# Layer 1 fused loop: the first layer norm's normalise step on ScalarE is placed in the following trip, with the TensorE waits for the shared small PSUM bank adapted

A Trainium2 kernel in raw Bass, reviewed for correctness before it was run.

## The reference

~~~python
import numpy as np
import jax
import jax.numpy as jnp
def _softmax(x, axis=-1):
    return jax.nn.softmax(x, axis=axis)
def _gelu(x):
    return jax.nn.gelu(x, approximate=True)
def _silu(x):
    return jax.nn.silu(x)
def _sigmoid(x):
    return jax.nn.sigmoid(x)
def _layernorm(x, axis=-1, eps=1e-05):
    m = jnp.mean(x, axis=axis, keepdims=True)
    v = jnp.var(x, axis=axis, keepdims=True)
    return (x - m) / jnp.sqrt(v + eps)
def _scatter_add(tgt, idx, src, axis=0):
    return tgt.at[idx].add(src)
def _segment_sum(src, seg, n):
    return jax.ops.segment_sum(src, seg, n)
kernel_name = 'mk_adj_ffn_d2_adj_r2_75583d'
def setup_inputs(seed: int=0):
    np.random.seed(seed)
    _w = jnp.asarray
    def _rec_inputs():
        import jax
        import jax.numpy as jnp
        _gk = jax.random.key(seed)
        x = -8.015e-05 + 0.9999 * jax.random.normal(jax.random.fold_in(_gk, 1), (128, 128, 128), jnp.float32)
        _a = jax.random.bernoulli(jax.random.fold_in(_gk, 2), 0.125, (128, 128, 128))
        _a = jnp.logical_or(_a, jnp.swapaxes(_a, -1, -2))
        _a = jnp.logical_or(_a, jnp.eye(128, dtype=bool))
        _af = _a.astype(jnp.float32)
        _af = _af * jax.random.uniform(jax.random.fold_in(_gk, 3), (128, 128, 128), jnp.float32, 0.05, 0.999837)
        adj = _af
        _nm = jnp.ones((128, 128), dtype=bool)
        nodemask = jnp.where(_nm, 1.0, 0.0).astype(jnp.float32)
        return (x, adj, nodemask)
    x, adj, nodemask = _rec_inputs()
    def _L0_gnn_setup():
        import jax, jax.numpy as jnp
        import numpy as np
        GROUPS = [list(range(25)), [0, 1, 2, 3, 4, 5, 6, 7, 8], [0, 9, 10, 11, 12, 13, 14], [6, 7, 8, 12, 13, 14], [3, 4, 5, 9, 10, 11]]
        B, N, D_IN, D_HID = (4096, 25, 128, 256)
        def _graph_conv(x, adj, W, b):
            n = adj.shape[-1]
            A = adj + jnp.eye(n, dtype=adj.dtype)
            deg = jnp.sum(A, axis=-1)
            deg_safe = jnp.where(deg == 0, 1.0, deg)
            dinv = jnp.where(deg == 0, 0.0, deg_safe ** (-0.5))
            norm_adj = dinv[:, :, None] * A * dinv[:, None, :]
            support = jnp.einsum('bnd,de->bne', x, W)
            out = jnp.einsum('bnm,bme->bne', norm_adj, support) + b
            return jax.nn.relu(out)
        key = jax.random.key(seed)
        ks = jax.random.split(key, 7)
        s1 = float(np.sqrt(6.0 / (D_IN + D_HID)))
        s2 = float(np.sqrt(6.0 / (D_HID + D_IN)))
        return {'x': jax.random.normal(ks[0], (B, N, D_IN), dtype=jnp.float32), 'adj': jax.random.uniform(ks[1], (B, N, N), dtype=jnp.float32), 'W1': jax.random.uniform(ks[2], (5, D_IN, D_HID), jnp.float32, -s1, s1), 'b1': jnp.zeros((5, D_HID), dtype=jnp.float32), 'W2': jax.random.uniform(ks[3], (5, D_HID, D_IN), jnp.float32, -s2, s2), 'b2': jnp.zeros((5, D_IN), dtype=jnp.float32), 'fusion_w': jnp.ones((5,), dtype=jnp.float32)}
    _L0_gnn_all = _L0_gnn_setup()
    _L0_gnn_in = {k: v for k, v in _L0_gnn_all.items() if k in ('W1', 'b1', 'W2', 'b2', 'fusion_w')}
    del _L0_gnn_all
    def _L0_ffn_setup():
        import jax, jax.numpy as jnp
        import numpy as np
        B, S, D, H, E, K = (8, 4096, 128, 512, 8, 2)
        key = jax.random.key(seed)
        ks = jax.random.split(key, 7)
        s_in = 1.0 / np.sqrt(D)
        s_hid = 1.0 / np.sqrt(H)
        return {'x': jax.random.normal(ks[0], (B, S, D), dtype=jnp.float32), 'Wg': jax.random.uniform(ks[1], (E, D), jnp.float32, -s_in, s_in), 'bg': jax.random.uniform(ks[2], (E,), jnp.float32, -s_in, s_in), 'W1': jax.random.uniform(ks[3], (E, H, D), jnp.float32, -s_in, s_in), 'b1': jax.random.uniform(ks[4], (E, H), jnp.float32, -s_in, s_in), 'W2': jax.random.uniform(ks[5], (E, D, H), jnp.float32, -s_hid, s_hid), 'b2': jax.random.uniform(ks[6], (E, D), jnp.float32, -s_hid, s_hid)}
    _L0_ffn_all = _L0_ffn_setup()
    _L0_ffn_in = {k: v for k, v in _L0_ffn_all.items() if k in ('Wg', 'bg', 'W1', 'b1', 'W2', 'b2')}
    del _L0_ffn_all
    def _L1_gnn_setup():
        import jax, jax.numpy as jnp
        import numpy as np
        EPS = 1e-08
        key = jax.random.key(seed)
        kH, kA, kW = jax.random.split(key, 3)
        B, N, IN, OUT = (32, 256, 128, 128)
        H = jax.random.normal(kH, (B, N, IN), dtype=jnp.float32)
        A = jax.random.uniform(kA, (B, N, N), dtype=jnp.float32)
        mask = jnp.ones((B, N), dtype=jnp.float32)
        W = jax.random.normal(kW, (OUT, IN), dtype=jnp.float32) * (1.0 / np.sqrt(IN))
        b = jnp.zeros((OUT,), dtype=jnp.float32)
        return {'H': H, 'A': A, 'mask': mask, 'W': W, 'b': b}
    _L1_gnn_all = _L1_gnn_setup()
    _L1_gnn_in = {k: v for k, v in _L1_gnn_all.items() if k in ('W', 'b')}
    del _L1_gnn_all
    def _L1_ffn_setup():
        import jax, jax.numpy as jnp
        import numpy as np
        B, A = (2048, 8)
        IN, OUT = (128, 128)
        SH1, SH2 = (128, 128)
        EH1, EH2 = (128, 64)
        E, TOPK = (4, 2)
        def _shared_mlp(x, W1, b1, W2, b2, W3, b3):
            h = jax.nn.relu(x @ W1 + b1)
            h = jax.nn.relu(h @ W2 + b2)
            return h @ W3 + b3
        def _experts_mlp(x, eW1, eb1, eW2, eb2, eW3, eb3):
            h = jax.nn.relu(jnp.einsum('baf,efh->ebah', x, eW1) + eb1[:, None, None, :])
            h = jax.nn.relu(jnp.einsum('ebah,ehg->ebag', h, eW2) + eb2[:, None, None, :])
            o = jnp.einsum('ebag,ego->ebao', h, eW3) + eb3[:, None, None, :]
            return jnp.moveaxis(o, 0, -1)
        key = jax.random.key(seed)
        ks = jax.random.split(key, 16)
        s = 0.05
        return {'x': jax.random.normal(ks[0], (B, A, IN), jnp.float32), 'sW1': jax.random.normal(ks[1], (IN, SH1), jnp.float32) * s, 'sb1': jnp.zeros((SH1,), jnp.float32), 'sW2': jax.random.normal(ks[2], (SH1, SH2), jnp.float32) * s, 'sb2': jnp.zeros((SH2,), jnp.float32), 'sW3': jax.random.normal(ks[3], (SH2, OUT), jnp.float32) * s, 'sb3': jnp.zeros((OUT,), jnp.float32), 'eW1': jax.random.normal(ks[4], (E, IN, EH1), jnp.float32) * s, 'eb1': jnp.zeros((E, EH1), jnp.float32), 'eW2': jax.random.normal(ks[5], (E, EH1, EH2), jnp.float32) * s, 'eb2': jnp.zeros((E, EH2), jnp.float32), 'eW3': jax.random.normal(ks[6], (E, EH2, OUT), jnp.float32) * s, 'eb3': jnp.zeros((E, OUT), jnp.float32), 'gW': jax.random.normal(ks[7], (IN, E), jnp.float32) * s, 'gb': jnp.zeros((E,), jnp.float32)}
    _L1_ffn_all = _L1_ffn_setup()
    _L1_ffn_in = {k: v for k, v in _L1_ffn_all.items() if k in ('sW1', 'sb1', 'sW2', 'sb2', 'sW3', 'sb3', 'eW1', 'eb1', 'eW2', 'eb2', 'eW3', 'eb3', 'gW', 'gb')}
    del _L1_ffn_all
    return {'x': x, 'adj': adj, 'nodemask': nodemask, 'L0_gnn_W1': _L0_gnn_in['W1'], 'L0_gnn_b1': _L0_gnn_in['b1'], 'L0_gnn_W2': _L0_gnn_in['W2'], 'L0_gnn_b2': _L0_gnn_in['b2'], 'L0_gnn_fusion_w': _L0_gnn_in['fusion_w'], 'L0_ffn_Wg': _L0_ffn_in['Wg'], 'L0_ffn_bg': _L0_ffn_in['bg'], 'L0_ffn_W1': _L0_ffn_in['W1'], 'L0_ffn_b1': _L0_ffn_in['b1'], 'L0_ffn_W2': _L0_ffn_in['W2'], 'L0_ffn_b2': _L0_ffn_in['b2'], 'L1_gnn_W': _L1_gnn_in['W'], 'L1_gnn_b': _L1_gnn_in['b'], 'L1_ffn_sW1': _L1_ffn_in['sW1'], 'L1_ffn_sb1': _L1_ffn_in['sb1'], 'L1_ffn_sW2': _L1_ffn_in['sW2'], 'L1_ffn_sb2': _L1_ffn_in['sb2'], 'L1_ffn_sW3': _L1_ffn_in['sW3'], 'L1_ffn_sb3': _L1_ffn_in['sb3'], 'L1_ffn_eW1': _L1_ffn_in['eW1'], 'L1_ffn_eb1': _L1_ffn_in['eb1'], 'L1_ffn_eW2': _L1_ffn_in['eW2'], 'L1_ffn_eb2': _L1_ffn_in['eb2'], 'L1_ffn_eW3': _L1_ffn_in['eW3'], 'L1_ffn_eb3': _L1_ffn_in['eb3'], 'L1_ffn_gW': _L1_ffn_in['gW'], 'L1_ffn_gb': _L1_ffn_in['gb']}
def reference(x, adj, nodemask, L0_gnn_W1, L0_gnn_b1, L0_gnn_W2, L0_gnn_b2, L0_gnn_fusion_w, L0_ffn_Wg, L0_ffn_bg, L0_ffn_W1, L0_ffn_b1, L0_ffn_W2, L0_ffn_b2, L1_gnn_W, L1_gnn_b, L1_ffn_sW1, L1_ffn_sb1, L1_ffn_sW2, L1_ffn_sb2, L1_ffn_sW3, L1_ffn_sb3, L1_ffn_eW1, L1_ffn_eb1, L1_ffn_eW2, L1_ffn_eb2, L1_ffn_eW3, L1_ffn_eb3, L1_ffn_gW, L1_ffn_gb):
    import jax
    import jax.numpy as jnp
    def _L0_gnn_ref(x, adj, W1, b1, W2, b2, fusion_w):
        import jax, jax.numpy as jnp
        import numpy as np
        GROUPS = [list(range(25)), [0, 1, 2, 3, 4, 5, 6, 7, 8], [0, 9, 10, 11, 12, 13, 14], [6, 7, 8, 12, 13, 14], [3, 4, 5, 9, 10, 11]]
        B, N, D_IN, D_HID = (4096, 25, 128, 256)
        def _graph_conv(x, adj, W, b):
            n = adj.shape[-1]
            A = adj + jnp.eye(n, dtype=adj.dtype)
            deg = jnp.sum(A, axis=-1)
            deg_safe = jnp.where(deg == 0, 1.0, deg)
            dinv = jnp.where(deg == 0, 0.0, deg_safe ** (-0.5))
            norm_adj = dinv[:, :, None] * A * dinv[:, None, :]
            support = jnp.einsum('bnd,de->bne', x, W)
            out = jnp.einsum('bnm,bme->bne', norm_adj, support) + b
            return jax.nn.relu(out)
        norm_w = jax.nn.softmax(fusion_w)
        fused = jnp.zeros_like(x)
        for g, idx_list in enumerate(GROUPS):
            idx = jnp.asarray(idx_list)
            x_g = x[:, idx, :]
            adj_g = adj[:, idx][:, :, idx]
            h = _graph_conv(x_g, adj_g, W1[g], b1[g])
            out_g = _graph_conv(h, adj_g, W2[g], b2[g])
            fused = fused.at[:, idx, :].add(norm_w[g] * out_g)
        return fused
    def _L0_ffn_ref(x, Wg, bg, W1, b1, W2, b2):
        import jax, jax.numpy as jnp
        import numpy as np
        B, S, D, H, E, K = (8, 4096, 128, 512, 8, 2)
        gate_scores = jnp.einsum('bsd,ed->bse', x, Wg) + bg
        topk_scores, topk_idx = jax.lax.top_k(gate_scores, K)
        topk_probs = jax.nn.softmax(topk_scores, axis=-1)
        combine = jnp.sum(topk_probs[..., None] * jax.nn.one_hot(topk_idx, E, dtype=x.dtype), axis=-2)
        out = jnp.zeros_like(x)
        for e in range(E):
            h = jax.nn.relu(jnp.einsum('bsd,hd->bsh', x, W1[e]) + b1[e])
            y = jnp.einsum('bsh,dh->bsd', h, W2[e]) + b2[e]
            out = out + combine[..., e:e + 1] * y
        return out
    def _L1_gnn_ref(H, A, mask, W, b):
        import jax, jax.numpy as jnp
        import numpy as np
        EPS = 1e-08
        N = A.shape[-1]
        A_hat = A + jnp.eye(N, dtype=A.dtype)
        deg = A_hat.sum(axis=-1)
        dis = (deg + EPS) ** (-0.5)
        A_norm = dis[:, :, None] * A_hat * dis[:, None, :]
        H_lin = jnp.einsum('bni,oi->bno', H, W) + b
        out = jnp.einsum('bnm,bmo->bno', A_norm, H_lin)
        out = out * mask[:, :, None]
        return jax.nn.relu(out)
    def _L1_ffn_ref(x, sW1, sb1, sW2, sb2, sW3, sb3, eW1, eb1, eW2, eb2, eW3, eb3, gW, gb):
        import jax, jax.numpy as jnp
        import numpy as np
        B, A = (2048, 8)
        IN, OUT = (128, 128)
        SH1, SH2 = (128, 128)
        EH1, EH2 = (128, 64)
        E, TOPK = (4, 2)
        def _shared_mlp(x, W1, b1, W2, b2, W3, b3):
            h = jax.nn.relu(x @ W1 + b1)
            h = jax.nn.relu(h @ W2 + b2)
            return h @ W3 + b3
        def _experts_mlp(x, eW1, eb1, eW2, eb2, eW3, eb3):
            h = jax.nn.relu(jnp.einsum('baf,efh->ebah', x, eW1) + eb1[:, None, None, :])
            h = jax.nn.relu(jnp.einsum('ebah,ehg->ebag', h, eW2) + eb2[:, None, None, :])
            o = jnp.einsum('ebag,ego->ebao', h, eW3) + eb3[:, None, None, :]
            return jnp.moveaxis(o, 0, -1)
        all_out = _experts_mlp(x, eW1, eb1, eW2, eb2, eW3, eb3)
        shared = _shared_mlp(x, sW1, sb1, sW2, sb2, sW3, sb3)
        gates = jax.nn.softmax(x @ gW + gb, axis=-1)
        topv, topi = jax.lax.top_k(gates, TOPK)
        topw = jax.nn.softmax(topv, axis=-1)
        sel = jnp.take_along_axis(all_out, topi[:, :, None, :], axis=-1)
        gated = jnp.sum(sel * topw[:, :, None, :], axis=-1)
        return shared + gated
    x = x + _L0_gnn_ref(_layernorm(x, axis=-1), adj, L0_gnn_W1, L0_gnn_b1, L0_gnn_W2, L0_gnn_b2, L0_gnn_fusion_w)
    x = x + _L0_ffn_ref(_layernorm(x, axis=-1), L0_ffn_Wg, L0_ffn_bg, L0_ffn_W1, L0_ffn_b1, L0_ffn_W2, L0_ffn_b2)
    x = x + _L1_gnn_ref(_layernorm(x, axis=-1), adj, nodemask, L1_gnn_W, L1_gnn_b)
    x = x + _L1_ffn_ref(_layernorm(x, axis=-1), L1_ffn_sW1, L1_ffn_sb1, L1_ffn_sW2, L1_ffn_sb2, L1_ffn_sW3, L1_ffn_sb3, L1_ffn_eW1, L1_ffn_eb1, L1_ffn_eW2, L1_ffn_eb2, L1_ffn_eW3, L1_ffn_eb3, L1_ffn_gW, L1_ffn_gb)
    return x
_drawn_inputs = setup_inputs
def setup_inputs(seed=0):
    import zlib
    import numpy as np
    out = dict(_drawn_inputs(seed))
    spreads = {'L0_gnn_b1': (0.0, 0.78),
     'L0_gnn_b2': (0.0, 0.595),
     'L0_gnn_fusion_w': (1.0, 0.6),
     'L1_gnn_b': (0.0, 0.1),
     'L1_ffn_sb1': (0.0, 0.583),
     'L1_ffn_sb2': (0.0, 0.1),
     'L1_ffn_sb3': (0.0, 0.1),
     'L1_ffn_eb1': (0.0, 0.8),
     'L1_ffn_eb2': (0.0, 0.469),
     'L1_ffn_eb3': (0.0, 0.1),
     'L1_ffn_gb': (0.0, 0.351)}
    factors = {'L0_ffn_b1': 3.538, 'L0_ffn_b2': 2.67}
    for name, (base, spread) in spreads.items():
        noise = np.random.default_rng([zlib.crc32(name.encode()), seed]).standard_normal(out[name].shape)
        drawn = base * np.exp(spread * noise) if base else spread * noise
        out[name] = jnp.asarray(drawn.astype(out[name].dtype))
    for name, factor in factors.items():
        out[name] = (out[name] * factor).astype(out[name].dtype)
    return out
~~~

## The kernel before

This version passed the check below.

Parts that the change does not touch are left out, as marked.

~~~python
import numpy as np
import concourse.bass as bass
from concourse import mybir
from contextlib import ExitStack
F32 = mybir.dt.float32
F16 = mybir.dt.float16
F32R = mybir.dt.float32r
I32 = mybir.dt.int32
ALU = mybir.AluOpType
ACT = mybir.ActivationFunctionType
AX = mybir.AxisListType
P = 128
B = 128
N = P
D = P
R = 4
W = R * P
GROUPS = [list(range(25)), [0, 1, 2, 3, 4, 5, 6, 7, 8], [0, 9, 10, 11, 12, 13, 14], [6, 7, 8, 12, 13, 14],
          [3, 4, 5, 9, 10, 11]]
GN = [len(g) for g in GROUPS]
GPT = [P // n for n in GN]
GB = [-(-(-(-B // k)) // R) for k in GPT]
GOFF = [sum(GN[:g]) for g in range(len(GROUPS))]
GR = sum(GN)
NGB = sum(GB)
GHID = 256
E0 = 8
H0 = 512
HC = H0 // P
TILE = 512
NT = (2 * B * N + E0 * (TILE - 1)) // TILE
NTP = NT + NT % 2
TB = 8
NCOL = NTP * R
WW = HC * P + HC * D
EW = WW + HC + 2
E1 = 4
KV = 97
GWID = GHID + 2 * D + 2 + D
BIG = -3.0e38
# ... lines 41 to 68 left out
CF_W = CF_J + NTP
CH_U, CH_1, CH_I, CH_H = 0, P, 2 * P, 3 * P
CH_W = 3 * P + NCOL
def build(nc, x_tok, x_grp, a_grp, w_grp, fus, wg, bg, w_exp, a_t, w_gcn, b_gcn, mask_t,
          w_s, b_s, e_w1, e_w2, e_w3, b_e, b_out, gw, gb, cf_d, ch_d, sel_d, selp_d, out):
    xln_d = nc.dram_tensor("xln_scratch", (B * N, D), F32, kind="Internal").ap()
    y_d = nc.dram_tensor("expert_rows_scratch", (NTP * TILE, D), F32, kind="Internal").ap()
    c_d = [nc.dram_tensor(f"group_rows_scratch{g}", (GB[g] * R * GPT[g] * GN[g], D), F32, kind="Internal").ap()
           for g in range(len(GROUPS))]
    top = ExitStack()
    with top:
        def alloc(ctx, name, shape, dt=F32):
            return ctx.enter_context(nc.sbuf_tensor(name, shape, dt))
        def bank(ctx, name, shape, dt=F32):
            return ctx.enter_context(nc.psum_tensor(name, shape, dt))
        def sem(name):
            return top.enter_context(nc.semaphore(name))
# ... lines 86 to 122 left out
        with ExitStack() as ctx:
# ... lines 124 to 185 left out
            with nc.Block() as block:
# ... lines 187 to 220 left out
                def _(pool):
# ... lines 222 to 224 left out
                    plus = ident.unsqueeze(1).to_broadcast([P, R, P])
                    def body(i, p, first, middle, back):
                        j = i + p
                        if first:
                            pool.wait_ge(loaded[p], 16 * i + 32)
                            if middle:
                                pool.wait_ge(y_done, j)
                            nc.gpsimd.tensor_tensor(ag[p][:, :, :], ar[p][:, :, :], plus, ALU.add)\
# ... lines 233 to 242 left out
                def _(act):
# ... lines 244 to 246 left out
                    nc.scalar.activation(fe[:, :], fe[:, :], ACT.Exp).then_inc(fus_exp, 1)
                    def body(i, p, first, middle, back):
                        j = i + p
                        q = 1 - p
                        if middle:
                            act.wait_ge(t_done, j)
                            nc.scalar.activation(yt[:, :], p_t[:, :, :].rearrange("p r d -> p (r d)"), ACT.Copy)\
# ... lines 254 to 265 left out
                def _(pe):
                    def body(i, p, first, middle, back):
                        j = i + p
                        q = 1 - p
                        if middle:
                            pe.wait_ge(xs_ready, j)
                            for k in range(R):
# ... lines 273 to 283 left out
                        if first:
# ... lines 285 to 288 left out
                            last.then_inc(deg_done, 1)
                        if middle:
                            pe.wait_ge(ys_ready, j)
                            for k in range(R):
                                last = nc.tensor.transpose(p_t[:, k, :], ys[:, k, :], ident)
                            last.then_inc(t_done, 1)
                        if back:
# ... lines 296 to 301 left out
                            last.then_inc(o_done, 1)
                        if middle:
                            pe.wait_ge(w_loaded[q], 8 * i + 16 if p else 8 * i)
                            pe.wait_ge(yt_ready, j)
# ... lines 306 to 312 left out
                def _(dve):
# ... lines 314 to 330 left out
                    dve.sem_inc(os_ready, 1)
                    def body(i, p, first, middle, back):
                        j = i + p
                        q = 1 - p
                        if first:
# ... lines 336 to 338 left out
                            last.then_inc(stat_s, 1)
                        if middle:
                            dve.wait_ge(y_done, j)
                            nc.vector.tensor_tensor(ys[:, :, :], p_y[:, :, :],
# ... lines 343 to 357 left out
                        if first:
# ... lines 359 to 364 left out
                            nc.vector.tensor_scalar(nz[p][:, :], nz[p][:, :], -1.0, 1.0, ALU.mult, ALU.add)\
                              .then_inc(dinv_s, 1)
                        if middle:
                            dve.wait_ge(w_loaded[q], 8 * i + 16 if p else 8 * i)
                            if back:
# ... lines 370 to 400 left out
        with ExitStack() as ctx:
            RG = 2 * R
            NB = B // RG
# ... lines 404 to 424 left out
            root_done = sem("r_root_done")
            nb_ready = sem("r_nb_ready")
            xl_ready = sem("r_xl_ready")
            t_done = sem("r_t_done")
# ... lines 429 to 432 left out
            with nc.Block() as block:
# ... lines 434 to 471 left out
                def _(act):
                    def body(i, p, first, second, third, last_):
                        j = i + p
                        if third:
                            act.wait_ge(stored[p], 8 * i - 15)
                            act.wait_ge(nb_ready, j - 1)
                            act.sem_inc(passed, 1)
                            for k in range(RG):
# ... lines 480 to 521 left out
                def _(dve):
# ... lines 523 to 526 left out
                    def body(i, p, first, second, third, last_):
# ... lines 528 to 530 left out
                        if third:
                            dve.wait_ge(root_done, j - 1)
                            nc.vector.scalar_tensor_tensor(nb[p][:, :], mv[p][:, :, 0], -1.0, root[p][:, :],
                                                           ALU.mult, ALU.mult).then_inc(nb_ready, 1)
                        if second:
                            rows = xtok[:, bass.ds(RG * b, RG), :]
# ... lines 537 to 784 left out
        NC = 13
# ... lines 786 to 1014 left out
        with ExitStack() as ctx:
            NB = B // R
# ... lines 1017 to 1025 left out
            root = [alloc(ctx, f"root_l{k}", [P, 2 * R]) for k in range(2)]
            rd = alloc(ctx, "rd", [P, R])
            nb = [alloc(ctx, f"nb{k}", [P, R]) for k in range(2)]
            dm = alloc(ctx, "dm", [P, R])
# ... lines 1030 to 1039 left out
            cws = alloc(ctx, "cws", [P, P // (R * E1), R, E1], F32R)
            cwt = alloc(ctx, "cwt", [KV, P], F32R)
            outx = [alloc(ctx, f"outx{p}", [P, R, D]) for p in range(2)]
            sm = [alloc(ctx, f"sm{k}", [P, R, E1]) for k in range(6)]
            sv = [alloc(ctx, f"sv{k}", [P, R]) for k in range(8)]
            p_h = [bank(ctx, f"p_lh{k}", [P, W]) for k in range(2)]
            p_t = bank(ctx, "p_lt", [P, R, D])
            p_hl = bank(ctx, "p_hl", [P, R, D])
            p_ag = bank(ctx, "p_ag", [P, R, D])
            p_sm = bank(ctx, "p_sm", [P, 512])
            p_cb = bank(ctx, "p_cb", [P, R, D])
            p_out = bank(ctx, "p_out", [P, R, D])
            LG, CT = 16, P
            flat = lambda t: t[:, :, :].rearrange("p r d -> p (r d)")
            set_ = sem("l_set")
            v_s = sem("l_v_s")
            cw_s = sem("l_cw_s")
            a_loaded = pair("l_a_loaded")
            gathered = pair("l_gathered")
            idx_ready = sem("l_idx_ready")
            a_ready = sem("l_a_ready")
            x2_ready = sem("l_x2_ready")
            deg_done = sem("l_deg_done")
            pre_ready = [sem(f"l_pre_ready{k}") for k in range(2)]
            root_done = [sem(f"l_root_done{k}") for k in range(2)]
            nb_ready = [sem(f"l_nb_ready{k}") for k in range(2)]
            ln = [sem(f"l_norm_steps{k}") for k in range(2)]
            x3_ready = sem("l_x3_ready")
            rd_ready = sem("l_rd_ready")
            weigh = sem("l_weigh_steps")
            sx = sem("l_router_steps")
            xn_ready = [sem(f"l_xn_ready{k}") for k in range(2)]
            t3_done = sem("l_t3_done")
            t4_done = sem("l_t4_done")
            x3t_ready = sem("l_x3t_ready")
            x4t_ready = sem("l_x4t_ready")
            hl_done = sem("l_hl_done")
            gg_ready = sem("l_gg_ready")
            ag_done = sem("l_ag_done")
            gr_ready = sem("l_gr_ready")
            lg_done = sem("l_lg_done")
            d_ready = sem("l_d_ready")
            exp_done = sem("l_exp_done")
            cw_ready = sem("l_cw_ready")
            ct_done = sem("l_ct_done")
            cwt_ready = sem("l_cwt_ready")
            cb_done = sem("l_cb_done")
            h_done = sem("l_h_done")
            h_ready = sem("l_h_ready")
            rc_ready = sem("l_rc_ready")
            out_done = sem("l_out_done")
            out_ready = sem("l_out_ready")
            stored = pair("l_stored")
            SX = 17
            with nc.Block() as block:
                @block.sync
                def _(sp):
                    def load(j, p):
                        sp.dma_start(at[p][:, :, :], a_t[:, bass.ds(R * j, R), :]).then_inc(a_loaded[p], 16)
                    def store(j, p):
                        sp.wait_ge(out_ready, j + 2)
                        sp.dma_start(out.rearrange("b n d -> n b d")[:, bass.ds(R * j, R), :], outx[p][:, :, :])\
                          .then_inc(stored[p], 16)
                    load(0, 0)
                    load(1, 1)
                    for j in range(2, 4):
                        sp.wait_ge(ag_done, j - 1)
                        load(j, j % 2)
                    with sp.Fori(0, NB - 5, 2) as i:
                        for p in range(2):
                            sp.wait_ge(ag_done, i + p + 3)
                            load(i + p + 4, p)
                            store(i + p, p)
                    for j in range(NB - 4, NB):
                        store(j, j % 2)
                    for p in range(2):
                        sp.wait_ge(stored[p], 8 * NB + 1)
                @block.gpsimd
                def _(pool):
                    def gather(j, p):
                        nc.gpsimd.tensor_copy(idx[p][:, :, :], pos_i[:, :, bass.ds(R * j, R)]).then_inc(idx_ready, 1)
                        pool.wait_ge(idx_ready, j + 1)
                        pool.sem_inc(passed, 1)
                        for c in range(2):
                            for k in range(R):
                                pool.indirect_dma_start(
                                    out=yg[p][:, c, k, :], out_offset=None, in_=y_d,
                                    in_offset=bass.IndirectOffsetOnAxis(ap=idx[p][:, c, k:k + 1], axis=0))\
                                    .then_inc(gathered[p], 16)
                    def plus_one(j, p, n):
                        pool.wait_ge(a_loaded[p], n)
                        nc.gpsimd.tensor_tensor(at[p][:, :, :], at[p][:, :, :],
                                                ident.unsqueeze(1).to_broadcast([P, R, P]), ALU.add)\
                          .then_inc(a_ready, 1)
                    def roots(n, k):
                        pool.wait_ge(pre_ready[k], n)
                        w = (2 - k) * R
                        nc.gpsimd.tensor_tensor(root[k][:, 0:w], pre[k][:, 0:w], mhalf[:, 0:w], ALU.pow)\
                          .then_inc(root_done[k], 1)
                    gather(0, 0)
                    plus_one(0, 0, 16)
                    gather(1, 1)
                    plus_one(1, 1, 16)
                    roots(1, 0)
                    pool.wait_ge(x2_ready, 2)
                    gather(2, 0)
                    with pool.Fori(1, NB - 4, 2) as i:
                        for p in range(2):
                            j = i + p
                            plus_one(j + 1, p, 8 * i + 24)
                            roots(j, 1)
                            roots(j + 1, 0)
                            pool.wait_ge(x2_ready, 2 * j + 2)
                            gather(j + 2, 1 - p)
                    plus_one(NB - 2, 0, 8 * NB)
                    roots(NB - 3, 1)
                    roots(NB - 2, 0)
                    pool.wait_ge(x2_ready, 2 * (NB - 3) + 2)
                    gather(NB - 1, 1)
                    plus_one(NB - 1, 1, 8 * NB)
                    for j in (NB - 2, NB - 1):
                        roots(j, 1)
                        roots(j + 1, 0)
                    roots(NB, 1)
                @block.scalar
                def _(act):
                    act.sem_inc(stored[0], 1)
                    act.sem_inc(stored[1], 1)
                    act.wait_ge(set_, 2)
                    def relu(c, u, dst, bias):
                        act.wait_ge(h_done, 8 * c + u + 1)
                        nc.scalar.activation(dst, p_h[u % 2][:, :], ACT.Relu, bias=bias).then_inc(h_ready, 1)
                    def normalise(j, k, scale):
                        act.wait_ge(nb_ready[k], j + 1)
                        act.sem_inc(passed, 1)
                        for r in range(R):
                            last = nc.scalar.activation(
                                xn[k][:, r, :], xtok[:, bass.ds(R * j + r, 1), :].rearrange("p a d -> p (a d)"),
                                ACT.Identity, scale=scale[:, r:r + 1], bias=nb[k][:, r:r + 1])
                        last.then_inc(xn_ready[k], 1)
                    def body(i, p, first, middle, back, final):
                        j = i + p
                        if back:
                            act.wait_ge(t4_done, j - 1)
                            nc.scalar.activation(x4t[:, :], flat(p_ag), ACT.Copy).then_inc(x4t_ready, 1)
                        if final:
                            act.wait_ge(ct_done, j - 2)
                            nc.scalar.activation(cwt[0:3 * R * E1, :], p_sm[0:3 * R * E1, CT:CT + P], ACT.Copy)\
                              .then_inc(cwt_ready, 1)
                        if middle:
                            act.wait_ge(t3_done, j)
                            nc.scalar.activation(x3t[:, :], flat(p_t), ACT.Copy).then_inc(x3t_ready, 1)
                        if back:
                            act.wait_ge(d_ready, 2 * j - 3)
                            nc.scalar.activation(sm[1][:, :, :], sm[1][:, :, :], ACT.Exp).then_inc(exp_done, 1)
                            relu(j - 2, 0, he[0][:, :], be[:, 0:1])
                            relu(j - 2, 1, he[1][:, :], be[:, 1:2])
                        if middle:
                            act.wait_ge(ag_done, j)
                            for k in range(R):
                                last = nc.scalar.activation(gr[:, k, :], p_ag[:, k, :], ACT.Relu, scale=dm[:, k:k + 1])
                            last.then_inc(gr_ready, 1)
                        if back:
                            relu(j - 2, 2, he[2][:, :], be[:, 2:3])
                            act.wait_ge(d_ready, 2 * j - 2)
                            nc.scalar.activation(sv[4][:, :], sv[4][:, :], ACT.Exp).then_inc(exp_done, 1)
                            relu(j - 2, 3, he[3][:, :], be[:, 3:4])
                        if middle:
                            normalise(j - 1, 1, root[1])
                        if back:
                            relu(j - 2, 4, hs[0][:, :], bs[:, 0:1])
                            relu(j - 2, 5, rp[0][:, :], be[:, E1:E1 + 1])
                            relu(j - 2, 6, rp[1][:, :], be[:, E1 + 1:E1 + 2])
                        if first:
                            normalise(j, 0, rd)
                        if back:
                            relu(j - 2, 7, hs[1][:, :], bs[:, 1:2])
                    turns4(act, NB, body)
                @block.tensor
                def _(pe):
                    def product(c, u, mms):
                        pe.wait_ge(h_ready, 8 * c + u + 1)
                        for dst, lhs, rhs in mms:
                            last = nc.tensor.matmul(dst, lhs, rhs, start=True, stop=True)
                        last.then_inc(h_done, 1)
                    def spread(dst, pair_):
                        for k in range(R):
                            last = nc.tensor.matmul(dst[:, k, :], selp[:, k, pair_, :], cwt[0:2 * R * E1, :],
                                                    start=True, stop=True)
                        last.then_inc(cb_done, 1)
                    def up(c, e):
                        product(c, e, [(p_h[e % 2][:, :], w1[:, e, :], x4t[:, :])])
                    def second(c, u, pair_):
                        a = 2 * pair_
                        product(c, u, [(p_h[u % 2][0:64, :], w2[:, a, :], he[a][:, :]),
                                       (p_h[u % 2][64:128, :], w2[:, a + 1, :], he[a + 1][:, :])])
                    def body(i, p, first, middle, back, final):
                        j = i + p
                        c = j - 2
                        d = j - 3
                        q = 1 - p
                        if back:
                            pe.wait_ge(xn_ready[1], c + 1)
                            for k in range(R):
                                last = nc.tensor.transpose(p_ag[:, k, :], xn[1][:, k, :], ident)
                            last.then_inc(t4_done, 1)
                        if final:
                            pe.wait_ge(cw_ready, d + 1)
                            nc.tensor.transpose(p_sm[:, CT:CT + P],
                                                cws[:, :, :, :].rearrange("p c r e -> p (c r e)").bitcast(F32),
                                                ident).then_inc(ct_done, 1)
                        if final:
                            pe.wait_ge(cwt_ready, d + 1)
                            spread(p_cb, 0)
                        if back:
                            pe.wait_ge(x4t_ready, c + 1)
                            for k in range(R):
                                last = nc.tensor.matmul(p_sm[:, LG + k * E1:LG + (k + 1) * E1],
                                                        x4t[:, k * P:(k + 1) * P], gws[:, :], start=True, stop=True)
                            last.then_inc(lg_done, 1)
                        if final:
                            pe.wait_ge(out_ready, d + 1)
                            nc.tensor.matmul(flat(p_out), cwt[:, :], flat(vout), start=True, stop=False)
                            pe.wait_ge(h_ready, 8 * d + 10)
                            for k in range(R):
                                nc.tensor.matmul(p_out[:, k, :], hs[1][:, k * P:(k + 1) * P], ws[:, 2 * P:3 * P],
                                                 start=False, stop=False)
                        if middle:
                            pe.wait_ge(xn_ready[0], j)
                            for k in range(R):
                                last = nc.tensor.transpose(p_t[:, k, :], xn[0][:, k, :], ident)
                            last.then_inc(t3_done, 1)
                        if back:
                            up(c, 0)
                        if middle:
                            pe.wait_ge(x3t_ready, j)
                            for k in range(R):
                                last = nc.tensor.matmul(p_hl[:, k, :], x3t[:, k * P:(k + 1) * P], wgcn[:, :],
                                                        start=True, stop=True)
                            last.then_inc(hl_done, 1)
                        if back:
                            up(c, 1)
                        if middle:
                            pe.wait_ge(gg_ready, j)
                            for k in range(R):
                                last = nc.tensor.matmul(p_ag[:, k, :], at[q][:, k, :], gg[:, k, :],
                                                        start=True, stop=True)
                            last.then_inc(ag_done, 1)
                        if final:
                            spread(p_hl, 1)
                        if back:
                            up(c, 2)
                        if first:
                            if back:
                                pe.wait_ge(sx, SX * c + 1)
                            pe.wait_ge(a_ready, j + 1)
                            for k in range(R):
                                last = nc.tensor.matmul(p_sm[:, k:k + 1], at[p][:, k, :], ones[:, :],
                                                        start=True, stop=True)
                            last.then_inc(deg_done, 1)
                        if back:
                            up(c, 3)
                        if final:
                            for u in range(2):
                                pe.wait_ge(rc_ready, 2 * d + u + 1)
                                for k in range(R):
                                    last = nc.tensor.matmul(p_out[:, k, :], rc[u][:, k * P:(k + 1) * P], w3[:, u, :],
                                                            start=False, stop=(u == 1 and k == R - 1))
                            last.then_inc(out_done, 1)
                        if back:
                            product(c, 4, [(p_h[0][:, :], ws[:, 0:P], x4t[:, :])])
                            second(c, 5, 0)
                            second(c, 6, 1)
                            product(c, 7, [(p_h[1][:, :], ws[:, P:2 * P], hs[0][:, :])])
                    pe.wait_ge(set_, 4)
                    turns4(pe, NB, body)
                @block.vector
                def _(dve):
                    dve.sem_inc(h_ready, 2)
                    dve.sem_inc(out_ready, 1)
                    nc.vector.memset(ones[:, :], 1.0).then_inc(set_, 1)
                    nc.vector.memset(outx[1][:, 0, :], 1.0)
                    nc.vector.memset(outx[0][:, 0, :], 0.0).then_inc(v_s, 1)
                    dve.wait_ge(v_s, 1)
                    nc.vector.tensor_copy(cwt[:, :], outx[1][0:KV, 0, :])
                    nc.vector.tensor_copy(cws[:, :, :, :].rearrange("p c r e -> p (c r e)"), outx[0][:, 0, :])\
                      .then_inc(set_, 1)
                    nc.vector.tensor_copy(selp[:, :, :, :], selraw[:, :, :, :])
                    nc.vector.tensor_copy(vout[:, :, :], vraw[:, :, :]).then_inc(v_s, 1)
                    dve.wait_ge(v_s, 2)
                    for a, b in ((32, 64), (96, 97)):
                        hi = vout[a:b, :, :].bitcast(F32)
                        nc.vector.tensor_tensor(vout[a:b, :, :], vraw[a:b, :, :], hi, ALU.subtract)\
                          .then_inc(set_, 1)
                    pri = cf[:, CF_PRI + E0 - E1:CF_PRI + E0].unsqueeze(1).to_broadcast([P, R, E1])
                    over = lambda v: v[:, :].unsqueeze(2).to_broadcast([P, R, E1])
                    row = lambda j, r: xtok[:, bass.ds(R * j + r, 1), :].rearrange("p a d -> p (a d)")
                    def largest(src, v):
                        return nc.vector.tensor_reduce(v[:, :], src[:, :, :], AX.X, ALU.max)
                    def same(dst, src, v):
                        return nc.vector.tensor_tensor(dst[:, :, :], src[:, :, :], over(v), ALU.is_equal)
                    def times(dst, src, w):
                        return nc.vector.tensor_tensor(dst[:, :, :], src[:, :, :], w, ALU.mult)
                    def body(i, p, first, middle, back, final):
                        j = i + p
                        b = j - 1
                        def router(ins):
                            ins.then_inc(sx, 1)
                        def after(n):
                            dve.wait_ge(sx, SX * (j - 2) + n)
                        def choice(c, r):
                            ins = nc.vector.scalar_tensor_tensor(row(j, r), yg[p][:, c, r, :],
                                                                 prob[:, c, bass.ds(R * j + r, 1)], row(j, r),
                                                                 ALU.mult, ALU.add)
                            if r == R - 1:
                                ins.then_inc(x2_ready, 1)
                        def gcn_rows(r):
                            ins = nc.vector.scalar_tensor_tensor(gg[:, r, :], bgcn[:, :],
                                                                 root[0][:, R + r:R + r + 1], p_hl[:, r, :],
                                                                 ALU.mult, ALU.add)
                            if r == R - 1:
                                ins.then_inc(gg_ready, 1)
                        def stats(n, k, r):
                            ins = nc.vector.bn_stats(st[k][:, r, :], row(n, r))
                            if r == R - 1:
                                ins.then_inc(ln[k], 1)
                        if first:
                            dve.wait_ge(gathered[p], 64 * i + 128)
                            choice(0, 0)
                            choice(0, 1)
                            choice(0, 2)
                        if final:
                            dve.wait_ge(h_ready, 8 * j - 16)
                            dve.wait_ge(cb_done, 2 * j - 5)
                            nc.vector.tensor_tensor(rc[0][:, :], rp[0][:, :], flat(p_cb), ALU.mult)\
                              .then_inc(rc_ready, 1)
                        if back:
                            dve.wait_ge(lg_done, j - 1)
                            router(nc.vector.tensor_tensor(sm[0][:, :, :],
                                                           p_sm[:, LG:LG + R * E1].rearrange("p (r e) -> p r e", e=E1),
                                                           gbs[:, :].unsqueeze(1).to_broadcast([P, R, E1]), ALU.add))
                        if first:
                            choice(0, 3)
                        if back:
                            after(1)
                            router(largest(sm[0], sv[0]))
                        if first:
                            dve.wait_ge(x2_ready, 2 * j + 1)
                            choice(1, 0)
                        if back:
                            after(2)
                            nc.vector.tensor_tensor(sm[1][:, :, :], sm[0][:, :, :], over(sv[0]), ALU.subtract)\
                              .then_inc(d_ready, 1)
                        if first:
                            choice(1, 1)
                        if middle:
                            dve.wait_ge(hl_done, j)
                            for r in range(R):
                                gcn_rows(r)
                        if back:
                            dve.wait_ge(exp_done, 2 * j - 3)
                            router(nc.vector.tensor_reduce(sv[1][:, :], sm[1][:, :, :], AX.X, ALU.add))
                            after(3)
                            router(nc.vector.reciprocal(sv[1][:, :], sv[1][:, :]))
                            after(4)
                            router(times(sm[2], sm[1], over(sv[1])))
                        if back:
# ... lines 1407 to 1418 left out
                        if final:
                            dve.wait_ge(h_ready, 8 * j - 15)
                            dve.wait_ge(cb_done, 2 * j - 4)
                            nc.vector.tensor_tensor(rc[1][:, :], rp[1][:, :], flat(p_hl), ALU.mult)\
                              .then_inc(rc_ready, 1)
                        if middle:
                            dve.wait_ge(gr_ready, j)
                            batch = xtok[:, bass.ds(R * b, R), :]
                            nc.vector.tensor_tensor(batch, batch, gr[:, :, :], ALU.add).then_inc(x3_ready, 1)
                        if back:
                            after(8)
                            router(largest(sm[4], sv[7]))
                        if middle:
                            dve.wait_ge(x3_ready, j)
                            dve.sem_inc(passed, 1)
                            stats(b, 1, 0)
                        if back:
                            after(9)
                            router(same(sm[3], sm[4], sv[7]))
                        if middle:
                            stats(b, 1, 1)
                        if back:
                            after(10)
                            router(nc.vector.scalar_tensor_tensor(flat(sm[2]), flat(sm[3]), BIG, flat(sm[2]),
                                                                  ALU.mult, ALU.add))
                        if middle:
                            stats(b, 1, 2)
                        if back:
                            after(11)
                            router(largest(sm[2], sv[3]))
                        if middle:
                            stats(b, 1, 3)
                        if back:
# ... lines 1452 to 1454 left out
                            router(same(sm[4], sm[2], sv[3]))
                        if middle:
                            dve.wait_ge(ln[1], 2 * j - 1)
                            dve.sem_inc(passed, 1)
# ... lines 1459 to 1461 left out
                        if back:
                            after(13)
                            router(times(sm[4], sm[4], pri))
                        if middle:
                            dve.wait_ge(ln[1], 2 * j)
                            nc.vector.tensor_scalar(pre[1][:, 0:R], mv[1][:, :, 1], 1e-5, None, ALU.add)\
# ... lines 1468 to 1482 left out
                        if back:
                            after(16)
                            nc.vector.reciprocal(sv[5][:, :], sv[5][:, :])
                            router(same(sm[5], sm[4], sv[7]))
                        if middle:
                            dve.wait_ge(root_done[1], j)
                            nc.vector.scalar_tensor_tensor(nb[1][:, :], mv[1][:, :, 0], -1.0, root[1][:, 0:R],
                                                           ALU.mult, ALU.mult).then_inc(nb_ready[1], 1)
                        if first:
                            stats(j, 0, 3)
# ... lines 1493 to 1527 left out
                        if first:
                            dve.wait_ge(root_done[0], j + 1)
                            nc.vector.tensor_tensor(dm[:, :], root[0][:, R:2 * R], maskt[:, bass.ds(R * j, R)],
                                                    ALU.mult)
                            nc.vector.tensor_tensor(rd[:, :], root[0][:, 0:R], root[0][:, R:2 * R], ALU.mult)\
                              .then_inc(rd_ready, 1)
                            dve.wait_ge(rd_ready, j + 1)
                            nc.vector.scalar_tensor_tensor(nb[0][:, :], mv[0][:, :, 0], -1.0, rd[:, :],
                                                           ALU.mult, ALU.mult).then_inc(nb_ready[0], 1)
                    turns4(dve, NB, body)
def layout(x, adj, nodemask, L0_gnn_W1, L0_gnn_b1, L0_gnn_W2, L0_gnn_b2, L0_gnn_fusion_w, L0_ffn_Wg, L0_ffn_bg,
# ... lines 1539 to 1584 left out
def kernel(**inputs):
# ... lines 1586 to 1589 left out
    for name, a in layout(**{k: np.asarray(v) for k, v in inputs.items()}).items():
        arrays["in_" + name] = np.ascontiguousarray(a)
        args.append(nc.dram_tensor("in_" + name, a.shape, mybir.dt.from_np(a.dtype), kind="ExternalInput").ap())
    out = nc.dram_tensor("out_0", (B, N, D), F32, kind="ExternalOutput").ap()
# ... lines 1594 to 1597 left out
~~~

## The change

The first-stage normalise of a batch group waited at the end of a ScalarE trip for the last VectorE result of that trip, which held back `relu(j - 2, 7, ...)` and the next trip's PSUM copies. The change issues it as `normalise(j - 1, 0, rd)` at the head of the next trip's middle stage, just before the transposed rows are copied out. ScalarE can then finish the expert work and start the next `x4t` and `cwt` copies without waiting for `nb_ready[0]`. TensorE gets its own wait on `nb_ready[0]` before the router logits, because the old ScalarE order no longer implies it.

~~~diff
--- before.py
+++ after.py
@@ -1186,8 +1186,9 @@
                             act.wait_ge(ct_done, j - 2)
                             nc.scalar.activation(cwt[0:3 * R * E1, :], p_sm[0:3 * R * E1, CT:CT + P], ACT.Copy)\
                               .then_inc(cwt_ready, 1)
                         if middle:
+                            normalise(j - 1, 0, rd)
                             act.wait_ge(t3_done, j)
                             nc.scalar.activation(x3t[:, :], flat(p_t), ACT.Copy).then_inc(x3t_ready, 1)
                         if back:
                             act.wait_ge(d_ready, 2 * j - 3)
@@ -1209,10 +1210,8 @@
                         if back:
                             relu(j - 2, 4, hs[0][:, :], bs[:, 0:1])
                             relu(j - 2, 5, rp[0][:, :], be[:, E1:E1 + 1])
                             relu(j - 2, 6, rp[1][:, :], be[:, E1 + 1:E1 + 2])
-                        if first:
-                            normalise(j, 0, rd)
                         if back:
                             relu(j - 2, 7, hs[1][:, :], bs[:, 1:2])
                     turns4(act, NB, body)
                 @block.tensor
@@ -1252,8 +1251,10 @@
                             pe.wait_ge(cwt_ready, d + 1)
                             spread(p_cb, 0)
                         if back:
                             pe.wait_ge(x4t_ready, c + 1)
+                            if middle:
+                                pe.wait_ge(nb_ready[0], j)
                             for k in range(R):
                                 last = nc.tensor.matmul(p_sm[:, LG + k * E1:LG + (k + 1) * E1],
                                                         x4t[:, k * P:(k + 1) * P], gws[:, :], start=True, stop=True)
                             last.then_inc(lg_done, 1)
~~~

## The check

The check is the build for the chip, then a run in the instruction-level simulator with its race detector on. The run must end, and the outputs must be finite and agree with the reference within bounds. The ways it can end:

A. it passes
B. a data race: two accesses to the same memory (SBUF, PSUM or DRAM) that nothing orders, a PSUM bank conflict among them
C. a semaphore race: a wait that different increments can meet, or an increment or clear that is not ordered with a wait and can change what the wait sees
D. deadlock or hang: instructions wait on each other for ever, whether the build finds the cycle, the simulator stops, or the run times out
E. NaN or inf turns up in an output or on the way
F. wrong values: finite, but they differ from the reference by more than the check allows
G. a read of memory that was never written or still holds another tile's data, or an access out of bounds
H. the build refuses the kernel: no space, an operand or instruction that the hardware rules do not allow, or a check of the builder such as low-precision accumulation
I. the chip stops the program with an error

## The review, before the run

The move takes one wait (`nb_ready[0]`) and four activations from the end of ScalarE trip j-1 to the middle of trip j. Two questions follow: which buffers now live longer, and which orderings came only from the old position.

**Counts.** `normalise(j - 1, 0, rd)` waits `nb_ready[0] >= j`, and VectorE gives that increment at the end of trip j-1. It runs for j = 1..NB, so `xn_ready[0]` still rises NB times. The j-th rise now comes in ScalarE trip j, and TensorE waits `xn_ready[0], j` in that same trip. The new `pe.wait_ge(nb_ready[0], j)` runs for j = 2..NB and never asks for more than NB. VectorE is the only incrementer and nothing clears the semaphore.

**`rd` and `nb[0]`, one buffer each.** VectorE rewrites both at the end of trip j, while ScalarE now reads the previous values in trip j. Earlier in trip j VectorE passes `dve.wait_ge(hl_done, j)`. That follows `x3t_ready`, `t3_done`, `xn_ready[0]` = j, and so the four activations. Safe.

**`xtok`.** The activations read group j-1, which VectorE updates in place in trip j (`batch`, b = j-1). That update waits `gr_ready, j`, which ScalarE issues after the moved normalise. The `choice` writes of trip j touch group j only. Safe.

**`xn[0]`.** TensorE's reads in trip j-1 end at `t3_done` = j-1. ScalarE waited for that in trip j-1, before this trip's write.

**`dm`.** VectorE writes it before `nb[0]`. ScalarE reads it in the `gr` activation, after the moved wait in the same trip. The next write follows `gr_ready`.

**Lost implications on ScalarE.** Three operations no longer follow `nb_ready[0]`.
- `relu(.., 7, ..)` uses `p_h[1]` and `hs[1]`. The previous readers of `hs[1]` precede product 7 in TensorE order.
- The `x4t` copy is covered by `t4_done`, which follows product 4 of the previous trip, the last reader of the old `x4t`.
- The `cwt` copy follows `ct_done`, after the earlier TensorE reads of `cwt`.

**Lost implications on TensorE.** `x4t_ready` and `cwt_ready` used to carry `nb_ready[0]`.
- The logits write `p_sm`, where VectorE read the degree columns in trip j-1. The new wait restores that order, including j = 2, which has no final stage.
- `spread(p_cb, 0)` overwrites `p_cb`. VectorE's read of it in trip j-1 was already awaited by TensorE through `rc_ready`. The same holds for the `rc[1]` read of `p_hl`, and `gg_ready` covers the `gcn_rows` read.
- The next degree product follows `xn_ready[0]`, and therefore the previous degree read, also at j = 1.

**`p_sm` and the CT transpose.** This is the place that deserves the least trust. The Trainium skill page "PSUM — Partial Sum Buffer" says that different engines must be kept apart by bank and quadrant, even at disjoint columns. The transpose into `p_sm[:, CT:CT + P]` comes before the new wait and is gated by `cw_ready`. The VectorE lines with the degree read are not shown.

In the old code that transpose was not behind normalise(j-1, 0) either. The last `h_ready` wait of TensorE trip j-1 needs only relu 5, and `xn_ready[1]` = j-1 comes before the old normalise. Its ordering is therefore unchanged from a version that passed. ScalarE's read of the CT columns follows that transpose through `ct_done` and inherits the order.

**Deadlock.** TensorE trip j needs the end of VectorE trip j-1, which needs only trip j-1 work of the other engines. The old `x4t_ready` wait already implied this. ScalarE now needs `t4_done` and `ct_done` before the normalise, and TensorE issues both before its `xn_ready[0]` wait. No cycle.

**Build and numerics.** The `j - 1` index form is already used by `normalise(j - 1, 1, root[1])`. Two consecutive TensorE waits already occur before the degree product. The arithmetic is unchanged.

A 90%, B 5%, C 1%, D 2%, E 0.3%, F 0.7%, G 0.3%, H 0.5%, I 0.2%.

Forecast: A.

## The result

The version passed the check.

## An earlier try

An earlier version of this change failed with a data race:

~~~text
PsumBankConflict: PSUM bank conflict (core 0): PE WRITE(p_sm) and the earlier DVE READ(p_sm) both use PSUM bank 5, partitions 0-31, and nothing orders them: the earlier instruction is DVE instruction #1739 and engine PE is only synchronized with DVE instructions through #1733. Two engines may not access one 2048-byte PSUM bank within the same 32-partition quadrant at the same time, reads included and whether or not their bytes overlap (here partitions 0-127 on DVE and 0-127 on PE): the bank is one single-ported RAM per partition and the hardware does not arbitrate. On trn2 the NEFF runs to completion and NRT reports TRAINIUM_NC_ERROR_TYPE_PSUM_COLLISION (NRT_EXEC_COMPLETED_WITH_ERR, code 1004), a colliding read can return corrupted data and a colliding Activation or DVE write is mostly dropped; measured for every pairing of a PE write, an Activation read or write and a DVE read or write in one block, clean across quadrants and across banks. Order the two with a semaphore wait, or put them on different banks. (neuron-cc's scheduler fences such pairs, in a pass concourse does not run; Tile serializes the accesses to each PSUM bank.)
[cut]
~~~

From that version to this one:

~~~diff
--- before.py
+++ after.py
@@ -1246,18 +1246,20 @@
                             pe.wait_ge(cw_ready, d + 1)
                             nc.tensor.transpose(p_sm[:, CT:CT + P],
                                                 cws[:, :, :, :].rearrange("p c r e -> p (c r e)").bitcast(F32),
                                                 ident).then_inc(ct_done, 1)
                         if final:
                             pe.wait_ge(cwt_ready, d + 1)
                             spread(p_cb, 0)
                         if back:
                             pe.wait_ge(x4t_ready, c + 1)
+                            if middle:
+                                pe.wait_ge(nb_ready[0], j)
                             for k in range(R):
                                 last = nc.tensor.matmul(p_sm[:, LG + k * E1:LG + (k + 1) * E1],
                                                         x4t[:, k * P:(k + 1) * P], gws[:, :], start=True, stop=True)
                             last.then_inc(lg_done, 1)
                         if final:
                             pe.wait_ge(out_ready, d + 1)
                             nc.tensor.matmul(flat(p_out), cwt[:, :], flat(vout), start=True, stop=False)
                             pe.wait_ge(h_ready, 8 * d + 10)
                             for k in range(R):
~~~

## Which parts matter

Each of these was run through the same check:

- the change without its part at lines 1190 to 1190 (from `act.wait_ge(t3_done, j)`) of the kernel before: deadlocked ("DeadlockException: Deadlock detected! / simulate(): machine quiescent with 54 timeline(s) still parked — deadlock: /   core 0 I-2952: parked on SemWait { wait: SyncWait { sync_type: semaphore, id: 220, ant_name: Some("l_ag_done"), wait_mode: sem_ge_imm, wait_value: Some(1), wait_reg: None }, receive_overhead_ns: 0 }")
- the change without its part at lines 1213 to 1214 (from `if first:`) of the kernel before: failed with a data race ("RaceCondition: Single-core race (core 0) / WRITE(xn0) without proper synchronization with prior op WRITE(xn0) which is Activation instruction #981, but this WRITE is only synchronized with Activation instructions through #980. / Prior Instruction I-3264 : ACT Activation out=[dt.float32@xn0_set:[[512, 128], [1, 128]]] in=[dt.float32@xtok_set:[[16384, 128], [1, 128]], dt.float32@nb0_set:[[4, 128], [1, 1]], dt.float32@rd_set:[[4, 128], [1, 1]], 0] func=ActivationFunctionType.Identity ")
- the change without its part at lines 1256 to 1256 (from `for k in range(R):`) of the kernel before: failed with a data race ("PsumBankConflict: PSUM bank conflict (core 0): PE WRITE(p_sm) and the earlier DVE READ(p_sm) both use PSUM bank 5, partitions 0-31, and nothing orders them: the earlier instruction is DVE instruction #1739 and engine PE is only synchronized with DVE instructions through #1733. Two engines may not access one 2048-byte PSUM bank within the same 32-partition quadrant at the same time, reads included and whether or not their bytes overlap (here partitions 0-127 on DVE and 0-127 on PE): the bank is one single-ported RAM per partition and the hardware does not")

## Why

The change moves one wait and its four activations. It is safe only if every needed order that came from the old place still holds.

**The logits write into `p_sm`.** VectorE reads the degree columns of `p_sm` late in a trip; that line is left out, and its place is inferred. In the version before, `normalise(j, 0, rd)` stood near the end of ScalarE's trip, before relu 7, with a wait on `nb_ready[0]`. The next trip's `x4t` copy stood behind it in ScalarE order. TensorE's `pe.wait_ge(x4t_ready, c + 1)` therefore also meant that VectorE had finished the preceding trip's layer-norm chain, the degree read included.

After the move, `x4t_ready` no longer says so. The order now comes from `pe.wait_ge(nb_ready[0], j)`. VectorE gives that increment at the end of trip j-1, after `root_done[0]`, which follows `pre_ready[0]`. That `pre[0]` is built from the degree read is inferred from the lines shown.

The earlier try and the run without this wait, which by the diff are the same code, decide this place. Both stopped at a `PsumBankConflict` between a PE write and an earlier DVE read of `p_sm`, with PE "only synchronized with DVE instructions through #1733" and the read at #1739. The tool names no source line for the write. That adding the wait directly before the logits cures it fits the logits matmuls. The degree outputs and the logits use different columns, and the tool reports the conflict "whether or not their bytes overlap".

**The count of that wait.** In trip j the increments number j when VectorE has ended trips 0 to j-1. The value j is therefore reached without any VectorE work of trip j. Asking for j + 1 would need the end of VectorE's trip j, which passes `lg_done`, given after this same wait. That would be a cycle (not run). `if middle:` skips the wait in the drain trips that have no middle stage, where the preceding trip had no first stage.

**The place of the normalise.** In trip j TensorE waits `xn_ready[0], j` before the transposes that give `t3_done`. ScalarE must therefore issue the normalise before its own `act.wait_ge(t3_done, j)`, as it does. Placed after that wait, each engine would wait for the other (not run).

With the new call left out and the old one deleted, nothing increments `xn_ready[0]`. TensorE stops in trip 1 before the matmuls that give `ag_done`. The printed wait, `l_ag_done` for value 1, matches `sp.wait_ge(ag_done, j - 1)` at j = 2. ScalarE's own wait for that value lies behind `t3_done`.

**One write of `xn[0]` per group.** With the old call kept as well, the run reported WRITE(xn0) against an earlier Activation WRITE(xn0). In the version that passed, the `t3_done` wait of trip j-1 lies between one group's normalise and the next. With both calls no such wait separates the two calls for one group, and ScalarE's own order does not satisfy the detector.

**`rd`, `nb[0]` and `dm`.** ScalarE now reads the first two in the trip in which VectorE rewrites them. VectorE reaches the rewrite only after `dve.wait_ge(hl_done, j)`, which follows `x3t_ready`, `t3_done` and `xn_ready[0]`. The `dm` rewrite follows `gr_ready`.

**Not settled.** The order of the `CT` transpose against the degree read rests on lines left out. That transpose stands before the new wait in its trip. The pass shows that the detector found it ordered, but not by which line. No timing is shown, so whether the move saves time is open.

## On a chip

No chip run is shown. By the Trainium skill's page "PSUM — Partial Sum Buffer", accesses by two engines to one bank and quadrant at the same time raise an error and can corrupt data, and the detector's pass speaks to that only as far as the simulator follows the semaphores as the chip does, which nothing shown settles. The speed of the new order on a chip also rests on nothing shown.

## The review in hindsight

The forecast was right. The deciding step is "`x4t_ready` and `cwt_ready` used to carry `nb_ready[0]`", followed by "The new wait restores that order". The review found by reading the same edge that the earlier try lost, and it matched the new wait to the write it protects.

It also treated the bank as the unit instead of the columns. It saw that the `CT` transpose comes before the new wait, and it closed that suspicion by showing that the old code did not put the transpose behind this normalise either. The count behind this holds: `h_ready` starts at 2, so `product(c, 7, ...)` needs only relus 0 to 5, which stood before the old normalise.

Its deadlock paragraph gave the right order, with `t4_done` and `ct_done` issued before TensorE's `xn_ready[0]` wait. The run with the new call left out shows how much hangs on that call.

## What to carry to other kernels

When a wait moves later on one engine, list everything behind its old place that signals other engines, and ask which of those signals carried the old wait's meaning along. Where a later engine relied on it, add a direct wait on the original semaphore, with the count that covers the access to be ordered (here the one that the preceding trip reaches), and check that reaching it needs nothing given after the new wait. Check PSUM by bank and quadrant, since two engines that use different columns of one bank and quadrant still need an order. When a producer call moves, delete the old call and place the new one before any wait that depends on its result.
